# A change to a kernel

A Trainium2 kernel in raw Bass. Each change is traced through the code before it is run; then its result is given, and at the end why.

## The inputs

From the reference program:

~~~python
kernel_name = 'mk_lm_tower_d1_tok_ids768_r4_acb811'
~~~

The reference program's inputs, by name, type and shape:

~~~text
x: int32 [64, 128]
itok_BS_0_1003: int32 [64, 128]
itok_BS_0_5: int32 [64, 128]
mask_BS_i1_0: int32 [64, 128]
L0_tok_problem_table: float32 [12504, 192]
L0_tok_skill_table: float32 [254, 192]
L0_tok_correct_table: float32 [6, 192]
L0_tok_segment_table: float32 [3, 192]
L0_tok_pe: float32 [128, 192]
L0_tok_combine_w: float32 [1, 5]
L0_tok_combine_b: float32 [1]
L0_attn_qkv_w: float32 [2304, 192]
L0_attn_qkv_b: float32 [2304]
L0_attn_proj_w: float32 [192, 768]
L0_attn_proj_b: float32 [192]
L0_ffn_ln1_g: float32 [192]
L0_ffn_ln1_b: float32 [192]
L0_ffn_qkv_w: float32 [192, 576]
L0_ffn_qkv_b: float32 [576]
L0_ffn_proj_w: float32 [192, 192]
L0_ffn_proj_b: float32 [192]
L0_ffn_ln2_g: float32 [192]
L0_ffn_ln2_b: float32 [192]
L0_ffn_gate_w: float32 [192, 8]
L0_ffn_w1: float32 [8, 192, 768]
L0_ffn_b1: float32 [8, 768]
L0_ffn_w2: float32 [8, 768, 192]
L0_ffn_b2: float32 [8, 192]
~~~

## The kernel

This version passes the check below. Parts that the changes do not touch are left out, as marked.

~~~python
from contextlib import ExitStack, contextmanager
import numpy as np
import concourse.bass as bass
from concourse import mybir
F32 = mybir.dt.float32
F16 = mybir.dt.float16
I32 = mybir.dt.int32
U32 = mybir.dt.uint32
ALU = mybir.AluOpType
ACT = mybir.ActivationFunctionType
AX = mybir.AxisListType.X
P = 128
D = 192
DB = D - P
HEADS = 12
HALF = 384
# ... lines 17 to 23 stand in the diff
GROUP = 4
def wait(eng, sem, value):
    if not (isinstance(value, int) and value <= 0):
        eng.wait_ge(sem, value)
def waits_apart(eng, over, *waits):
    waits = [(sem, value if isinstance(value, int) else eng.to_reg(value)) for sem, value in waits]
    eng.wait_ge(*over)
    for sem, value in waits:
        wait(eng, sem, value)
def pipeline(eng, n_seq, turn, alone=1, unroll=2):
    def one_turn(t, place):
        def run(step, behind, *args):
            s = t - behind
            if not isinstance(t, int) or 0 <= s < n_seq:
                step(s, (place - behind) % unroll, *args)
# ... lines 39 to 60 left out
def build(nc, A, out):
    n_seq = A["x"].shape[1]
    S_ALL = n_seq * D
    with ExitStack() as whole:
        def sb(name, shape, dt, ctx=whole):
            return ctx.enter_context(nc.sbuf_tensor(name, shape, dt))
        def sem(name):
            return whole.enter_context(nc.semaphore(name))
# ... lines 69 to 74 left out
        pairs = [whole.enter_context(nc.psum_tensor(f"banks{i}", [P, 2, 512], F32)) for i in range(4)]
# ... lines 76 to 89 left out
def phases(nc, A, out, h_all, ident, ident16, ones_rows, neg_low, half_pow, pairs, sb, sem, n_seq):
    psum = [pairs[i // 2][:, i % 2, :] for i in range(8)]
    with ExitStack() as later:
# ... lines 93 to 95 left out
        given = SecondWeights(kept, sem, n_seq)
# ... lines 97 to 106 left out
def first_attention(nc, A, h_all, ident, ident16, ones_rows, neg_low, half_pow, pairs, given, route, sb, sem, n_seq):
# ... lines 108 to 111 left out
    SCALE = float(HD) ** -0.5 / W2
# ... lines 113 to 128 left out
    rows = [[sb(f"{n}_rows{u}", [P, D], F32) for u in range(2)] for n in ("problem", "skill", "pair")]
# ... lines 130 to 167 left out
    bank_w = [pairs[2][:, u, :] for u in range(2)]
# ... lines 169 to 182 left out
    weights_ready = sem("a_weights_ready")
# ... lines 184 to 225 left out
    with block:
        @block.sync
        def _(sp):
# ... lines 229 to 235 left out
            for m in range(sizes[3]):
                at = n_corr * m
# ... lines 238 to 293 left out
        def _(act):
# ... lines 295 to 309 left out
            def take_qk(s, u, j):
                act.wait_ge(part_filled[j], s + 1)
                wait(act, scores_filled[j // 2], s - 1)
                dst, scale = ((q, -SCALE), (k, 1.0))[j % 2]
                nc.scalar.activation(dst[u][:, HALF * (j // 2):HALF * (j // 2 + 1)], bank_w[j % 2][:, 0:HALF], ACT.Copy,
                                     scale=scale).then_inc(qk_ready[j], 1)
# ... lines 316 to 355 left out
        def _(dve):
# ... lines 357 to 454 left out
            def ot_low(t, u, j):
                dve.wait_ge(ot_hi_ready[j], t + 1)
                c = slice(3 * j, 3 * j + 3)
                nc.vector.tensor_tensor(ot_lo[:, c, :].rearrange("p c k -> p (c k)"), bank_o[j][:, 0:HALF],
                                        ot_hi[:, c, :].rearrange("p c k -> p (c k)"), ALU.subtract).then_inc(ot_lo_ready[j], 1)
            def add_output(t, u):
                dve.wait_ge(out_filled, t + 1)
                dve.wait_ge(bias_added, t + 1)
                nc.vector.scalar_tensor_tensor(h_all[:, seq(t)], bank_o[0][:, 0:D], 1.0 / W2, h_all[:, seq(t)],
                                               ALU.mult, ALU.add).then_inc(h_ready, 1)
# ... lines 465 to 468 left out
            dve.wait_ge(weights_ready, 1)
            to_lo(w_qk.a_lo[:], stage[:, 0, :], w_qk.a_hi[:]).then_inc(split_step, 1)
            dve.wait_ge(weights_ready, 2)
            to_lo(w_qk.b_lo[0:DB, :], stage[0:DB, 1, :], w_qk.b_hi[0:DB, :]).then_inc(split_step, 1)
            dve.wait_ge(weights_ready, 5)
# ... lines 474 to 477 left out
            nc.vector.tensor_tensor(bias_out[:], bank_o[0][:, 0:D], bias_out[:], ALU.add).then_inc(split_step, 1)
            dve.wait_ge(weights_ready, 7)
# ... lines 480 to 506 left out
        def _(pe):
# ... lines 508 to 516 left out
            def transpose_y(s, u):
# ... lines 518 to 521 left out
                nc.tensor.transpose(bank_w[0][:, P:2 * P], y[u][:, P:2 * P], ident[:]).then_inc(xt_filled, 1)
# ... lines 523 to 609 left out
class SecondWeights:
# ... lines 611 to 618 left out
        self.norm1 = sb("u_norm1", [P, 4], F32)
        self.norm2 = sb("u_norm2", [P, 4], F32)
        self.bv = sb("u_bv_col", [P, 2], F32)
        self.expert_no = sb("u_expert_no", [P, N_EXP], F32)
        self.token_rows = sb("u_token_rows", [P, n_seq], F32)
        self.loaded = sem("b_loaded")
    def load(self, nc, sp, A, route):
# ... lines 626 to 643 left out
        sp.dma_start(self.expert_no[:], A["expert_no"].partition_broadcast(P)).then_inc(done, 16)
# ... lines 645 to 647 left out
def second_attention(nc, A, h_all, ident, ident16, ones_rows, half_pow, pairs, given, route, mix, table, sb, sem, n_seq):
# ... lines 649 to 652 left out
    SCALE = float(HD) ** -0.5 / (W_SCALE * W_SCALE)
# ... lines 654 to 656 left out
    w_p = given.wp
    w_g = Split(sb, "u_g", N_EXP)
    gain1 = sb("u_gain1", [P, 2], F32)
# ... lines 660 to 662 left out
    bg_hi = sb("u_bg_hi", [33, N_EXP], F16)
    bqk_hi = sb("u_bqk_hi", [97, QK], F16)
    bv = sb("u_bv", [P, 2], F32)
    def ring(name, shape, dt, n=2):
# ... lines 667 to 675 stand in the diff
    xt = ring("u_xt", [P, 4, P], F16)
    q = ring("u_q", [P, CH * P], F32)
    k = ring("u_k", [P, CH * P], F32)
    v_hi = ring("u_v_hi", [P, HEADS, VW], F16)
    v_lo = ring("u_v_lo", [P, HEADS, HD], F16)
    low = ring("u_low", [P, 2, 3], F32)
    prob = ring("u_prob", [P, 2, 3, P], F32)
    pt_hi = ring("u_pt_hi", [P, 2, HALF], F16)
    pt_lo = ring("u_pt_lo", [P, 2, HALF], F16)
# ... lines 685 to 687 left out
    x1 = ring("u_x1_", [P, D], F32)
    stats2 = ring("u_stats2_", [P, 6], F32)
    moments2 = ring("u_moments2_", [P, 2], F32)
    var_eps = ring("u_var_eps", [P, 1], F32)
    rstd2 = ring("u_rstd2_", [P, 1], F32)
    z2 = ring("u_z2_", [P, D], F32)
# ... lines 694 to 708 stand in the diff
    all_ones = sb("u_all_ones", [P, P], F16)
    counted = ring("u_counted", [P, 2, N_EXP], F32)
    place = ring("u_place", [P, N_EXP], F32)
    picked_place = sb("u_picked_place", [P, N_EXP], F32)
    slot_f = ring("u_slot_f", [P, 2], F32)
    slot_now = ring("u_slot_now", [P, 2], I32)
    bank_st = pairs[0:2]
# ... lines 716 to 721 stand in the diff
    hi_ready = sem("b_hi_ready")
    bias_made = sem("b_bias_made")
    bv_made = sem("b_bv_made")
# ... lines 725 to 727 left out
    weights_ready = sem("b_weights_ready")
    consts_ready = sem("b_consts_ready")
    stats1_ready = sem("b_stats1_ready")
# ... lines 731 to 737 stand in the diff
    z_lo_ready = sem("b_z_lo_ready")
    xt_filled = sem("b_xt_filled")
    xt_ready = sem("b_xt_ready")
# ... lines 741 to 759 left out
    x1_ready = sem("b_x1_ready")
    h_ready = sem("b_h_ready")
    stats2_ready = sem("b_stats2_ready")
    moments2_ready = sem("b_moments2_ready")
    eps2_ready = sem("b_eps2_ready")
    rstd2_ready = sem("b_rstd2_ready")
# ... lines 766 to 777 stand in the diff
    e2_ready = sem("b_e2_ready")
    den_ready = sem("b_den_ready")
    gate_ready = sem("b_gate_ready")
    marked = sem("b_marked")
    atf_ready = sem("b_atf_ready")
    picked_ready = sem("b_picked_ready")
# ... lines 784 to 788 left out
    slot_ready = sem("b_slot_ready")
    slot_now_ready = sem("b_slot_now_ready")
    queued = [sem(f"b_queued{u}") for u in range(4)]
# ... lines 792 to 797 stand in the diff
    def capped(t, more):
        return n_seq if isinstance(t, int) and t + more >= n_seq else t + more + 1
    block = nc.Block()
    with block:
        @block.sync
        def _(sp):
# ... lines 804 to 806 left out
            for a in range(TILE // P):
                sp.dma_start(route.total[route.tokens + a * P:route.tokens + (a + 1) * P, :], mix.padding[:, a, 0:D]).then_inc(mix.total_set, 16)
            with sp.Fori(0, n_seq) as t:
                sp.wait_ge(h_ready, t + 1)
                sp.dma_start(route.total[bass.ds(P * t, P), :], h_all[:, seq(t)]).then_inc(mix.total_set, 16)
            table.pad_queues(sp, route, mix)
            for e in range(mix.EARLY):
                sp.wait_ge(mix.lo_ready, 3 * e + 3)
                sp.wait_ge(mix.folded, N_EXP)
                mix.load(sp, A, mix.STAGES + e)
# ... lines 817 to 834 stand in the diff
            def add_x1(t, u):
                pool.wait_ge(x1_ready, t + 1)
                nc.gpsimd.tensor_tensor(h_all[:, seq(t)], h_all[:, seq(t)], x1[u % 2][:], ALU.add).then_inc(h_ready, 1)
            def gap_of(t, u):
                pool.wait_ge(top_ready, t + 1)
# ... lines 840 to 854 stand in the diff
                wait(pool, count_filled, t - 1)
                nc.gpsimd.tensor_tensor(picked_any[u % 2][:], picked[u % 2][:, 0, :], picked[u % 2][:, 1, :], ALU.add).then_inc(any_ready, 1)
            def places(t, u):
                pool.wait_ge(count_out, t + 1)
# ... lines 859 to 893 stand in the diff
                pool.wait_ge(queued[u], 8 * n_seq)
        @block.scalar
        def _(act):
            act.wait_ge(given.loaded, given.LOADS)
            act.wait_ge(gain_ready, 4)
            for w, st, gain in ((w_qk, given.qk, gain1), (w_v, given.v, gain1), (w_g, given.g, gain2)):
                for i, dst in enumerate((w.a_hi, w.b_hi)):
                    nc.scalar.activation(dst[:], st[:, i, :], ACT.Copy, scale=gain[:, i:i + 1]).then_inc(hi_ready, 1)
            def z_high(s, u):
                act.wait_ge(z_ready, s + 1)
# ... lines 904 to 906 left out
            def z2_high(t, u):
                act.wait_ge(z2_ready, t + 1)
                wait(act, queued[u], 8 * (t - u))
# ... lines 910 to 913 left out
            def take_xt(s, u):
# ... lines 915 to 918 left out
                nc.scalar.copy(xt[u % 2][:].rearrange("p c k -> p (c k)"), bank_w[0].bitcast(F16)[:, 0:4 * P]).then_inc(xt_ready, 1)
            def take_q(s, u):
# ... lines 921 to 923 left out
                nc.scalar.activation(q[u % 2][:], bank_w[0][:, 0:HALF], ACT.Copy, scale=-SCALE).then_inc(q_ready, 1)
            def take_k(s, u):
# ... lines 926 to 928 left out
                nc.scalar.activation(k[u % 2][:], bank_w[1][:, 0:HALF], ACT.Copy, scale=1.0).then_inc(k_ready, 1)
            def v_high(s, u):
# ... lines 931 to 933 left out
                nc.scalar.copy(v_hi[u % 2][:, :, 0:HD], bank_w[0][:, 0:D].rearrange("p (h d) -> p h d", d=HD)).then_inc(v_hi_ready, 1)
# ... lines 935 to 950 left out
            def take_xm(t, u):
                act.wait_ge(xm_filled, t + 1)
                wait(act, logits_filled, t)
                nc.scalar.copy(xm[:].rearrange("p k t -> p (k t)"), bank_w[1].bitcast(F16)[:, 0:3 * P]).then_inc(xm_ready, 1)
            def counts(t, u):
                act.wait_ge(count_filled, t + 1)
                wait(act, running_ready, t - 1)
# ... lines 958 to 965 stand in the diff
                run(second_exp, 6)
                run(take_ot, 4)
                run(take_xm, 5)
# ... lines 969 to 980 left out
            pipeline(act, n_seq, turn, AHEAD + 2, 4)
# ... lines 982 to 985 left out
        def _(dve):
# ... lines 987 to 989 left out
            ones = [(o_norm[:, D:D + 1], 1.0)] + [(v_hi[u][:, :, HD:VW], W_SCALE) for u in range(2)]
            ones += [(parts[u][:, NB - 1, i:i + 1], 1.0) for u in range(2) for i in (0, 32)]
            for dst, value in zeros:
                nc.vector.memset(dst, value).then_inc(zeroed, 1)
            dve.wait_ge(zeroed, len(zeros))
            for dst, value in ones:
                nc.vector.memset(dst, value).then_inc(zeroed, 1)
            dve.wait_ge(given.loaded, given.LOADS)
            for i in range(2):
                nc.vector.tensor_scalar(gain1[:, i:i + 1], given.norm1[:, 2 * i:2 * i + 1], W_SCALE, None, ALU.mult).then_inc(gain_ready, 1)
                nc.vector.tensor_scalar(gain2[:, i:i + 1], given.norm2[:, 2 * i:2 * i + 1], W_SCALE, None, ALU.mult).then_inc(gain_ready, 1)
            dve.wait_ge(gain_ready, 4)
            dve.wait_ge(bv_made, 1)
            nc.vector.tensor_tensor(bv[:, 0:1], bank_e[:, 0:1], given.bv[:, 0:1], ALU.add).then_inc(bv_ready, 1)
            nc.vector.tensor_tensor(bv[0:DB, 1:2], bank_e[0:DB, 1:2], given.bv[0:DB, 1:2], ALU.add).then_inc(bv_ready, 1)
            dve.wait_ge(bias_made, 1)
            for r in (64, 96):
                for i in range(2):
                    c = slice(i * HALF, (i + 1) * HALF)
                    nc.vector.tensor_tensor(given.qk_b[r:r + 1, c], bank_w[i][r:r + 1, 0:HALF], given.qk_b[r:r + 1, c], ALU.add
                                            ).then_inc(split_step, 1)
            for r in (0, 32):
                nc.vector.tensor_scalar(bg[r:r + 1, :], bank_o[r:r + 1, 0:N_EXP], W_SCALE, None, ALU.mult).then_inc(split_step, 1)
            dve.wait_ge(split_step, 6)
            for r in (64, 96):
                nc.vector.tensor_scalar(bqk_hi[r:r + 1, :], given.qk_b[r:r + 1, :], W_SCALE, None, ALU.mult).then_inc(split_step, 1)
# ... lines 1016 to 1019 left out
            nc.vector.scalar_tensor_tensor(w_qk.b_lo[96:97, :], given.qk_b[96:97, :], W_SCALE, bqk_hi[96:97, :], ALU.mult,
                                           ALU.subtract).then_inc(split_step, 1)
            nc.vector.tensor_copy(bias_g[0:1, :], bg_hi[0:1, :]).then_inc(split_step, 1)
            nc.vector.tensor_tensor(bias_g[32:33, :], bg[32:33, :], bg_hi[32:33, :], ALU.subtract).then_inc(split_step, 1)
            n_hi = 0
            for w, st, gain in ((w_qk, given.qk, gain1), (w_v, given.v, gain1), (w_g, given.g, gain2)):
                for i, (lo, hi, n) in enumerate(((w.a_lo, w.a_hi, P), (w.b_lo, w.b_hi, P if w is w_g else DB))):
                    n_hi += 1
                    dve.wait_ge(hi_ready, n_hi)
                    nc.vector.scalar_tensor_tensor(lo[0:n, :], st[0:n, i, :], gain[0:n, i:i + 1], hi[0:n, :],
                                                   ALU.mult, ALU.subtract).then_inc(split_step, 1)
            dve.wait_ge(out_bias_made, 1)
            nc.vector.tensor_tensor(w_p[64:65, 1, :], bank_o[64:65, 0:D], given.p_b[64:65, :], ALU.add).then_inc(split_step, 1)
            nc.vector.tensor_scalar(tokens[:], given.token_rows[:], 0.5, -float(TILE), ALU.mult, ALU.add).then_inc(tokens_ready, 1)
            dve.wait_ge(zeroed, len(zeros) + len(ones))
            dve.wait_ge(mix.consts_loaded, mix.CONSTS)
            nc.vector.tensor_scalar(mix.padding[:, :, D], mix.rest[:], 0.5, float(route.tokens), ALU.mult, ALU.add).then_inc(tokens_ready, 1)
            dve.wait_ge(split_step, 21)
            nc.vector.memset(stats1[0][:], 0.0).then_inc(weights_ready, 1)
            dve.wait_ge(weights_ready, 1)
            def first_stats(s, u):
                waits_apart(dve, (weights_ready, 1), (moments1_ready, s - 1))
                nc.vector.bn_stats(stats1[u % 2][:], h_all[:, seq(s)]).then_inc(stats1_ready, 1)
            def first_moments(s, u):
                waits_apart(dve, (weights_ready, 1), (stats1_ready, s + 1), (z_ready, s - 1), (scale1_ready, s - 1))
                nc.vector.bn_aggr(moments1[u % 2][:], stats1[u % 2][:]).then_inc(moments1_ready, 1)
            def make_z(s, u):
                dve.wait_ge(scale1_ready, s + 1)
                wait(dve, x1_ready, s - 3)
                wait(dve, z_lo_ready, s - 3)
                nc.vector.tensor_scalar(z[u][:], h_all[:, seq(s)], moments1[u % 2][:, 0:1], scale1[u % 2][:, 1:2],
                                        ALU.subtract, ALU.mult).then_inc(z_ready, 1)
            def z_low(s, u):
                dve.wait_ge(z_hi_ready, s + 1)
                hi, lo = hi_lo(u)
                nc.vector.tensor_tensor(lo, z[u][:], hi, ALU.subtract).then_inc(z_lo_ready, 1)
            def v_low(s, u):
                dve.wait_ge(v_hi_ready, s + 1)
                nc.vector.tensor_tensor(v_lo[u % 2][:], bank_w[0][:, 0:D].rearrange("p (h d) -> p h d", d=HD),
                                        v_hi[u % 2][:, :, 0:HD], ALU.subtract).then_inc(v_lo_ready, 1)
# ... lines 1060 to 1065 left out
            def pt_low(t, u, j):
                dve.wait_ge(pt_hi_ready[j], t + 1)
                nc.vector.tensor_tensor(pt_lo[j][:], bank_st[j][:, :, 0:HALF], pt_hi[j][:], ALU.subtract).then_inc(pt_lo_ready[j], 1)
            o_view = bank_o[:, 0:HEADS * VW].rearrange("p (h d) -> p h d", d=VW)
            def row_sums(t, u):
# ... lines 1071 to 1073 left out
                nc.vector.reciprocal(recip[:], o_view[:, :, HD]).then_inc(recip_ready, 1)
# ... lines 1075 to 1079 left out
            def make_x1(t, u):
                dve.wait_ge(out_filled, t + 1)
                dve.wait_ge(undo_ready, t + 1)
                wait(dve, h_ready, t - 1)
                nc.vector.scalar_tensor_tensor(x1[u % 2][:], z[u][:], undo[u][:, 0:1], bank_e[:, 0:D], ALU.mult, ALU.add
                                               ).then_inc(x1_ready, 1)
            def second_stats(t, u):
                waits_apart(dve, (weights_ready, 1), (x1_ready, t + 1), (moments2_ready, t - 1))
                nc.vector.bn_stats(stats2[u % 2][:], x1[u % 2][:]).then_inc(stats2_ready, 1)
            def second_moments(t, u):
                waits_apart(dve, (weights_ready, 1), (stats2_ready, t + 1), (z2_ready, t - 1))
                nc.vector.bn_aggr(moments2[u % 2][:], stats2[u % 2][:]).then_inc(moments2_ready, 1)
            def make_z2(t, u):
                w = u % 2
                dve.wait_ge(rstd2_ready, t + 1)
                wait(dve, z2_lo_ready, t - 1)
                nc.vector.tensor_scalar(z2[w][:], x1[w][:], moments2[w][:, 0:1], rstd2[w][:, 0:1],
                                        ALU.subtract, ALU.mult).then_inc(z2_ready, 1)
            def z2_low(t, u):
                dve.wait_ge(z2_hi_ready, t + 1)
                row = rows[u][:, 0:D].bitcast(F16)
# ... lines 1101 to 1127 stand in the diff
                wait(dve, slot_now_ready, t - 1)
                for i in range(2):
                    wait(dve, slot_ready, 2 * t + i)
                    nc.vector.tensor_tensor_reduce(picked_place[:], picked[w][:, i, :], place[w][:], 1.0, 0.0, ALU.mult, ALU.add,
# ... lines 1132 to 1143 stand in the diff
                run(normalise, 7)
                run(make_z2, 8)
                run(pt_low, 6, 1)
                run(pt_low, 6, 0)
# ... lines 1148 to 1154 left out
            pipeline(dve, n_seq, turn, AHEAD + 2, 4)
            dve.wait_ge(running_ready, n_seq)
            dve.wait_ge(mix.folded, N_EXP)
            nc.vector.tensor_tensor(mix.b1[:], bank_e[:, 2 * P:2 * P + N_EXP * HC], mix.b1_raw[:], ALU.add)
# ... lines 1159 to 1162 left out
        def _(pe):
            def mm(dst, lhsT, rhs, start, stop):
                return nc.tensor.matmul(dst, lhsT, rhs, start=start, stop=stop)
            pe.wait_ge(given.loaded, given.LOADS)
            ln1_b, ln2_b = given.norm1, given.norm2
            for c, m in ((0, P), (1, DB)):
                d = slice(c * P, c * P + m)
                mm(bank_e[0:m, c:c + 1], given.v[:, 0, d], ln1_b[:, 1:2], True, False)
                last = mm(bank_e[0:m, c:c + 1], given.v[0:DB, 1, d], ln1_b[0:DB, 3:4], False, True)
            last.then_inc(bv_made, 1)
            for r in (64, 96):
                for i in range(2):
                    c = slice(i * HALF, (i + 1) * HALF)
                    mm(bank_w[i][r:r + 1, 0:HALF], ln1_b[:, 1:2], given.qk[:, 0, c], True, False)
                    mm(bank_w[i][r:r + 1, 0:HALF], ln1_b[0:DB, 3:4], given.qk[0:DB, 1, c], False, True)
            for r in (0, 32):
                mm(bank_o[r:r + 1, 0:N_EXP], ln2_b[:, 1:2], given.g[:, 0, :], True, False)
                last = mm(bank_o[r:r + 1, 0:N_EXP], ln2_b[0:DB, 3:4], given.g[0:DB, 1, :], False, True)
            last.then_inc(bias_made, 1)
            pe.wait_ge(bv_ready, 2)
            pe.wait_ge(split_step, 6)
# ... lines 1184 to 1190 stand in the diff
                dst = bank_w[0].bitcast(F16)
                x = parts[u % 2]
                for i, b in ((0, 0), (1, 3)):
                    nc.tensor.transpose(dst[:, i * P:(i + 1) * P], x[:, b:b + 2, :].rearrange("p c k -> p (c k)"), ident16[:])
                for i, b in ((2, 2), (3, 2), (2, 5), (3, 6)):
                    r = slice(0, DB) if b == 2 else slice(DB, P)
# ... lines 1197 to 1200 left out
            def project(s, u, i):
                if i == 0:
                    pe.wait_ge(xt_ready, s + 1)
# ... lines 1204 to 1210 stand in the diff
                    col = slice((CH * i + c) * P, (CH * i + c + 1) * P)
                    dst = bank_w[i][:, c * P:(c + 1) * P]
                    for n, (x_part, w_part) in enumerate(w_qk.passes(*first, col, c_)):
                        last = mm(dst, w_part, x_part, n == 0, n == 4)
                last.then_inc((q_filled, k_filled)[i], 1)
            def project_v(s, u):
                pe.wait_ge(q_ready, s + 1)
                first, c_ = x_parts(u)
                for n, (x_part, w_part) in enumerate(w_v.passes(*first, slice(0, D), c_)):
                    last = mm(bank_w[0][:, 0:D], x_part, w_part, n == 0, n == 4)
# ... lines 1221 to 1254 left out
            def fold(t, u):
                if isinstance(t, int) and FOLD_AT <= t < FOLD_AT + N_EXP:
                    wait(pe, x1_ready, t)
                    mix.fold(nc, pe, bank_e, given.norm2, t - FOLD_AT)
            def transpose_o(t, u):
                pe.wait_ge(o_ready, t + 1)
                wait(pe, x1_ready, t)
                transpose_x(bank_e, o_norm).then_inc(ot_filled, 1)
            def project_out(t, u):
                pe.wait_ge(ot_ready, t + 1)
                mm(bank_e[:, 0:D], ot[:, 0:P], w_p[:, 0, :], True, False)
                mm(bank_e[:, 0:D], ot[:, P:2 * P], w_p[:, 1, :], False, True).then_inc(out_filled, 1)
# ... lines 1267 to 1273 stand in the diff
                    last = nc.tensor.transpose(dst[:, k * P:(k + 1) * P], rows[u][:, k * DB:(k + 1) * DB].bitcast(F16), ident16[:])
                last.then_inc(xm_filled, 1)
            def gate_logits(t, u):
                pe.wait_ge(xm_ready, t + 1)
                for n, (x_part, w_part) in enumerate(w_g.passes(xm[:, 0, :], xm[:, 1, :], xm[:, 2, :], slice(0, N_EXP))):
                    mm(bank_w[1][:, LOGITS], x_part, w_part, n == 0, False)
# ... lines 1280 to 1286 stand in the diff
                mm(bank_w[1][:, at0 + N_EXP:at0 + 2 * N_EXP], all_ones[:], picked_any[u % 2][:], True, True).then_inc(count_filled, 1)
            def turn(run):
                run(project_v, 1)
# ... lines 1290 to 1306 left out
            pe.wait_ge(x1_ready, n_seq)
# ... lines 1308 to 1310 left out
        self.tokens = n_seq * P
# ... lines 1312 to 1316 left out
class Mixture:
    STAGES = 5
    EARLY = 2
    AHEAD = N_EXP - STAGES
# ... lines 1321 to 1371 left out
    CONSTS = 16 * 6
    def split_high(self, nc, act, e):
        act.wait_ge(self.raw_loaded[e % self.STAGES], self.loads(e))
        u, c = e % self.STAGES, slice(e * HID, (e + 1) * HID)
        nc.scalar.activation(self.w1.a_hi[:, c], self.raw1[u][:, 0, :], ACT.Copy, scale=self.gain[:, 0:1]).then_inc(self.hi_ready, 1)
        nc.scalar.activation(self.w1.b_hi[:, c], self.raw1[u][:, 1, :], ACT.Copy, scale=self.gain[:, 1:2]).then_inc(self.hi_ready, 1)
        nc.scalar.activation(self.w2_hi[:, e * HC:(e + 1) * HC, :], self.raw2[u][:], ACT.Copy, scale=W_SCALE).then_inc(self.hi_ready, 1)
    def split_low(self, nc, dve, e):
        u, c, cc = e % self.STAGES, slice(e * HID, (e + 1) * HID), slice(e * HC, (e + 1) * HC)
        dve.wait_ge(self.hi_ready, 3 * e + 3)
        nc.vector.scalar_tensor_tensor(self.w1.a_lo[:, c], self.raw1[u][:, 0, :], self.gain[:, 0:1], self.w1.a_hi[:, c],
                                       ALU.mult, ALU.subtract).then_inc(self.lo_ready, 1)
        nc.vector.scalar_tensor_tensor(self.w1.b_lo[:, c], self.raw1[u][:, 1, :], self.gain[:, 1:2], self.w1.b_hi[:, c],
                                       ALU.mult, ALU.subtract).then_inc(self.lo_ready, 1)
        nc.vector.scalar_tensor_tensor(self.w2_lo[:, cc, :], self.raw2[u][:], W_SCALE, self.w2_hi[:, cc, :],
                                       ALU.mult, ALU.subtract).then_inc(self.lo_ready, 1)
# ... lines 1388 to 1396 left out
class TileTable:
# ... lines 1398 to 1431 left out
    def make(self, nc, dve, route, mix, bank, spread_out):
# ... lines 1433 to 1445 left out
        nc.vector.tensor_scalar(self.first_start[:], mix.start[:], 1.0 - TILE, None, ALU.add).then_inc(self.prepared, 1)
# ... lines 1447 to 1473 left out
    def spread(self, nc, pe, bank, spread_out, ident):
# ... lines 1475 to 1478 left out
def experts(nc, A, ident, ident16, half_pow, psum, route, mix, table, out, sb, sem):
# ... lines 1480 to 1482 left out
    META = D
    def ring(name, shape, dt, n=2):
        return [sb(f"{name}{u}", shape, dt) for u in range(n)]
# ... lines 1486 to 1488 left out
    is_first = sb("is_first", [P, A2], F32)
    more = sb("more", [P, A2], F32)
    gate = ring("gate", [P, A2], F32, 4)
# ... lines 1492 to 1502 left out
    more_ready = sem("c_more_ready")
    dest_ready = sem("c_dest_ready")
    meta_ready = sem("c_meta_ready")
# ... lines 1506 to 1526 left out
    with block:
        @block.sync
        def _(sp):
            sp.wait_ge(table_ready, 3)
            def load(j, u):
# ... lines 1532 to 1535 left out
                wait(sp, meta_ready, j - 1)
# ... lines 1537 to 1552 left out
        def _(pool):
            def targets(j, u):
                waits_apart(pool, (table_ready, 3), (x_loaded[u % 2], 8 * (j - u % 2) + 16), (y_stored, 32 * (j - 3)))
                nc.gpsimd.tensor_copy(dest[u][:], x_rows[u % 2][:, :, META]).then_inc(dest_ready, 1)
            def scatter(j, u):
                waits_apart(pool, (table_ready, 3), (dest_ready, j + 1), (y_ready, j + 1), (y_stored, 32 * j))
                for a in range(A2):
                    nc.gpsimd.indirect_dma_start(
                        out=route.total, out_offset=bass.IndirectOffsetOnAxis(ap=dest[u][:, a:a + 1].bitcast(U32), axis=0),
                        in_=y_out[u % 2][:, a, :], in_offset=None, compute_op=ALU.add).then_inc(y_stored, 16)
# ... lines 1563 to 1568 left out
        def _(act):
# ... lines 1570 to 1584 left out
            def gelu(j, u, c):
# ... lines 1586 to 1588 left out
                nc.scalar.activation(hf[c][:], bank_h[(HC * u + c) % DEPTH][:, 0:TILE], ACT.Gelu,
                                     bias=mix.b1[:, bass.ds(expert[u] * HC + c, 1)], scale=1.0 / W_SCALE).then_inc(gelu_ready, 1)
# ... lines 1591 to 1609 left out
            act.dma_start(out_rows[HALF_OUT:route.tokens, :].rearrange("(p k) d -> p (k d)", p=P),
                          route.total[HALF_OUT:route.tokens, :].rearrange("(p k) d -> p (k d)", p=P)).then_inc(out_stored, 16)
            act.wait_ge(out_stored, 32)
        @block.vector
        def _(dve):
# ... lines 1615 to 1619 left out
            def h_low(j, u, c):
                dve.wait_ge(h_hi_ready, j * HC + c + 1)
                nc.vector.tensor_tensor(h_lo[c][:], hf[c][:], h_hi[c][:], ALU.subtract).then_inc(h_lo_ready, 1)
            def gates_of(j, u):
                x = x_rows[u % 2]
                waits_apart(dve, (table_ready, 3), (x_loaded[u % 2], 8 * (j - u % 2) + 16))
# ... lines 1626 to 1634 stand in the diff
                nc.vector.scalar_tensor_tensor(y_sum[:], bank_y[u % 2][:, 0:A2 * D].rearrange("p (a d) -> p a d", d=D), 1.0 / W_SCALE,
                                               mix.b2[:, bass.ds(expert[u], 1), :].to_broadcast([P, A2, D]), ALU.mult, ALU.add
                                               ).then_inc(y_sum_ready, 1)
            def gate_y(j, u):
                dve.wait_ge(y_sum_ready, j + 1)
                dve.wait_ge(meta_ready, j + 1)
                wait(dve, y_stored, 32 * (j - 1))
                nc.vector.tensor_tensor(y_out[u % 2][:], y_sum[:], gate[u][:].unsqueeze(2).to_broadcast([P, A2, D]), ALU.mult
# ... lines 1643 to 1746 left out
~~~

## The check

Each version is built for the chip and then run in the instruction-level simulator with its race detector on. The run must end, and the outputs must be finite and agree with the reference within bounds. A version can fail by a data race, a semaphore race, a deadlock, NaN or inf, wrong values, a read of memory that it has not written, or a refusal by the build. The simulator fills memory that was never written with NaN and refuses most reads of bytes that still belong to an earlier tile. The race detector takes semaphore waits and drains, with what follows from them, as order. Queue order serves between TensorE's matmuls and transposes, except in the row-tile case below; on another engine it does not order a compute instruction's write after an earlier compute instruction's read, whatever the distance. It also counts as data races, when nothing orders them, two engines on one PSUM bank and 32-partition quadrant, reads included; two matmuls from different row tiles of one tiling mode into one bank and quadrant; and two Pool instructions in which different Q7 cores both read or both write the same 16 partitions, the cores being counted from each operand's start partition. A wait on an engine's compute instruction covers its earlier compute instructions. Most reads of SBUF or PSUM bytes last written under another tensor's name are refused, padding included.

## Change 1, to the kernel above

~~~diff
--- before.py
+++ after.py
@@ -17,7 +17,7 @@
 W_SCALE = 64.0
 LN_EPS = 1e-5
 N_EXP = 8
-ROW = D + 4
+ROW = D + 5
 HID = 768
 HC = HID // P
 TILE = 256
@@ -667,9 +667,8 @@
         return [sb(f"{name}{u}", shape, dt) for u in range(n)]
     stats1 = ring("u_stats1_", [P, 6], F32)
     moments1 = ring("u_moments1_", [P, 2], F32)
-    spread = ring("u_spread", [P, 2], F32)
-    scale1 = ring("u_scale1_", [P, 2], F32)
-    back = ring("u_back", [P, 1], F32)
+    spread = ring("u_spread", [P, 3], F32)
+    scale1 = ring("u_scale1_", [P, 3], F32)
     undo = ring("u_undo", [P, 1], F32, 4)
     z = ring("u_z", [P, D], F32, 4)
     parts = ring("u_parts", [P, NB, DB], F16)
@@ -694,15 +693,13 @@
     rows = ring("u_rows", [P, ROW], F32, 4)
     xm = sb("u_xm", [P, 3, P], F16)
     tokens = sb("u_tokens", [P, n_seq], F32)
-    first_gate = sb("u_first_gate", [P, 1], F32)
-    logits = sb("u_logits", [P, N_EXP], F32)
     top = sb("u_top", [P, 8], F32)
     at = sb("u_at", [P, 8], U32)
-    atf = sb("u_atf", [P, 2], F32)
     gap = sb("u_gap", [P, 1], F32)
-    e2 = sb("u_e2", [P, 1], F32)
     den = sb("u_den", [P, 1], F32)
-    both_pow = sb("u_both_pow", [P, 2], F32)
+    slope = sb("u_slope", [P, 3], F32)
+    offset = sb("u_offset", [P, 3], F32)
+    powers = sb("u_powers", [P, 3], F32)
     picked = ring("u_picked", [P, 2, N_EXP], F32)
     picked_any = ring("u_picked_any", [P, N_EXP], F16)
     before = sb("u_before", [P, P], F16)
@@ -716,6 +713,7 @@
     bank_w = [pairs[2][:, u, :] for u in range(2)]
     bank_o, bank_e = (pairs[3][:, u, :] for u in range(2))
     LOGITS = slice(2 * P, 2 * P + N_EXP)
+    NUMBERS, FIRST, SECOND = slice(D + 1, D + 3), slice(D + 3, D + 4), slice(D + 4, D + 5)
     COUNTS = slice(2 * P + 2 * N_EXP, 2 * P + 4 * N_EXP)
     zeroed = sem("b_zeroed")
     gain_ready = sem("b_gain_ready")
@@ -731,7 +729,6 @@
     moments1_ready = sem("b_moments1_ready")
     spread_ready = sem("b_spread_ready")
     scale1_ready = sem("b_scale1_ready")
-    back_ready = sem("b_back_ready")
     undo_ready = sem("b_undo_ready")
     z_ready = sem("b_z_ready")
     z_hi_ready = sem("b_z_hi_ready")
@@ -766,12 +763,10 @@
     z2_ready = sem("b_z2_ready")
     z2_hi_ready = sem("b_z2_hi_ready")
     z2_lo_ready = sem("b_z2_lo_ready")
-    first_gate_ready = sem("b_first_gate_ready")
     tokens_ready = sem("b_tokens_ready")
     xm_filled = sem("b_xm_filled")
     xm_ready = sem("b_xm_ready")
     logits_filled = sem("b_logits_filled")
-    logits_out = sem("b_logits_out")
     top_ready = sem("b_top_ready")
     at_ready = sem("b_at_ready")
     gap_ready = sem("b_gap_ready")
@@ -792,6 +787,7 @@
     def seq(s):
         return bass.ts(s, D)
     AHEAD = 3
+    CONSTS = 8
     FOLD_AT = 3
     def hi_lo(u):
         return (parts[u % 2][:, b:b + 3, :].rearrange("p c k -> p (c k)") for b in (0, 3))
@@ -817,18 +813,15 @@
         @block.gpsimd
         def _(pool):
             def first_scale(s, u):
-                waits_apart(pool, (consts_ready, 3), (moments1_ready, s + 1), (z_ready, s - 1))
-                nc.gpsimd.tensor_scalar(spread[u % 2][:, 0:1], moments1[u % 2][:, 1:2], LN_EPS, None, ALU.add).then_inc(spread_ready, 1)
-                nc.gpsimd.tensor_scalar(spread[u % 2][:, 1:2], moments1[u % 2][:, 1:2], 1.0 + LN_EPS, LN_EPS * LN_EPS, ALU.mult, ALU.add
-                                        ).then_inc(spread_ready, 1)
-                pool.wait_ge(spread_ready, 2 * s + 2)
-                nc.gpsimd.tensor_tensor(scale1[u % 2][:], spread[u % 2][:], both_pow[:], ALU.pow).then_inc(scale1_ready, 1)
-                waits_apart(pool, (consts_ready, 3), (scale1_ready, s + 1), (x1_ready, s - 3))
-                nc.gpsimd.tensor_tensor(back[u % 2][:], spread[u % 2][:, 1:2], scale1[u % 2][:, 1:2], ALU.mult).then_inc(back_ready, 1)
-                pool.wait_ge(back_ready, s + 1)
-                nc.gpsimd.tensor_tensor(undo[u][:], back[u % 2][:], scale1[u % 2][:, 0:1], ALU.mult).then_inc(undo_ready, 1)
+                waits_apart(pool, (consts_ready, CONSTS), (moments1_ready, s + 1), (z_ready, s - 1))
+                nc.gpsimd.scalar_tensor_tensor(spread[u % 2][:], slope[:], moments1[u % 2][:, 1:2], offset[:], ALU.mult, ALU.add
+                                               ).then_inc(spread_ready, 1)
+                pool.wait_ge(spread_ready, s + 1)
+                nc.gpsimd.tensor_tensor(scale1[u % 2][:], spread[u % 2][:], powers[:], ALU.pow).then_inc(scale1_ready, 1)
+                waits_apart(pool, (consts_ready, CONSTS), (scale1_ready, s + 1), (x1_ready, s - 3))
+                nc.gpsimd.tensor_tensor(undo[u][:], scale1[u % 2][:, 2:3], scale1[u % 2][:, 0:1], ALU.mult).then_inc(undo_ready, 1)
             def second_scale(t, u):
-                waits_apart(pool, (consts_ready, 3), (moments2_ready, t + 1), (z2_ready, t - 1))
+                waits_apart(pool, (consts_ready, CONSTS), (moments2_ready, t + 1), (z2_ready, t - 1))
                 nc.gpsimd.tensor_scalar(var_eps[u % 2][:], moments2[u % 2][:, 1:2], LN_EPS, None, ALU.add).then_inc(eps2_ready, 1)
                 pool.wait_ge(eps2_ready, t + 1)
                 nc.gpsimd.tensor_tensor(rstd2[u % 2][:], var_eps[u % 2][:], half_pow[:], ALU.pow).then_inc(rstd2_ready, 1)
@@ -840,15 +833,16 @@
                 wait(pool, e2_ready, t)
                 nc.gpsimd.tensor_tensor(gap[:], top[:, 1:2], top[:, 0:1], ALU.subtract).then_inc(gap_ready, 1)
             def expert_numbers(t, u):
-                waits_apart(pool, (consts_ready, 3), (at_ready, t + 1), (picked_ready, 2 * t))
-                nc.gpsimd.tensor_copy(atf[:], at[:, 0:2]).then_inc(atf_ready, 1)
+                waits_apart(pool, (consts_ready, CONSTS), (at_ready, t + 1), (queued[u], 8 * (t - u)))
+                nc.gpsimd.tensor_copy(rows[u][:, NUMBERS], at[:, 0:2]).then_inc(atf_ready, 1)
+            def take_token(t, u):
+                waits_apart(pool, (consts_ready, CONSTS), (queued[u], 8 * (t - u)))
+                nc.gpsimd.tensor_copy(rows[u][:, D:D + 1], tokens[:, bass.ds(t, 1)]).then_inc(marked, 1)
             def one_hot(t, u):
                 w = u % 2
-                waits_apart(pool, (consts_ready, 3), (atf_ready, t + 1), (slot_ready, 2 * t - 2), (queued[u], 8 * (t - u)))
-                nc.gpsimd.tensor_copy(rows[u][:, D:D + 1], tokens[:, bass.ds(t, 1)]).then_inc(marked, 1)
-                nc.gpsimd.tensor_copy(rows[u][:, D + 1:D + 2], atf[:, 0:1]).then_inc(marked, 1)
+                waits_apart(pool, (consts_ready, CONSTS), (atf_ready, t + 1), (slot_ready, 2 * t - 2))
                 for i in range(2):
-                    nc.gpsimd.tensor_scalar(picked[w][:, i, :], given.expert_no[:], atf[:, i:i + 1], None, ALU.is_equal
+                    nc.gpsimd.tensor_scalar(picked[w][:, i, :], given.expert_no[:], rows[u][:, D + 1 + i:D + 2 + i], None, ALU.is_equal
                                             ).then_inc(picked_ready, 1)
             def either(t, u):
                 pool.wait_ge(picked_ready, 2 * t + 2)
@@ -859,35 +853,46 @@
                 wait(pool, running_ready, t)
                 wait(pool, slot_ready, 2 * t - 2)
                 nc.gpsimd.tensor_tensor(place[u % 2][:], counted[u % 2][:, 0, :], route.running[:], ALU.add).then_inc(place_ready, 1)
+            def count_up(t, u):
                 pool.wait_ge(place_ready, t + 1)
                 nc.gpsimd.tensor_tensor(route.running[:], route.running[:], counted[u % 2][:, 1, :], ALU.add).then_inc(running_ready, 1)
+            def take_slots(t, u):
+                w = u % 2
+                waits_apart(pool, (consts_ready, CONSTS), (slot_ready, 2 * t + 2), (queued[(u + 2) % 4], 8 * (t - 2 - (u + 2) % 4) + 32))
+                nc.gpsimd.tensor_copy(slot_now[w][:], slot_f[w][:]).then_inc(slot_now_ready, 1)
             def enqueue(t, u):
                 w = u % 2
-                waits_apart(pool, (consts_ready, 3), (slot_ready, 2 * t + 2), (queued[(u + 2) % 4], 8 * (t - 2 - (u + 2) % 4) + 32))
-                nc.gpsimd.tensor_copy(slot_now[w][:], slot_f[w][:]).then_inc(slot_now_ready, 1)
-                waits_apart(pool, (consts_ready, 3), (slot_now_ready, t + 1), (marked, 2 * t + 2), (z2_lo_ready, t + 1),
-                            (gate_ready, 2 * t + 2))
+                waits_apart(pool, (consts_ready, CONSTS), (slot_now_ready, t + 1), (marked, t + 1), (z2_lo_ready, t + 1), (e2_ready, t + 1),
+                            (gate_ready, t + 1))
                 for i in range(2):
                     nc.gpsimd.indirect_dma_start(
                         out=route.x_queue, out_offset=bass.IndirectOffsetOnAxis(ap=slot_now[w][:, i:i + 1].bitcast(U32), axis=0),
                         in_=rows[u][:, :], in_offset=None).then_inc(queued[u], 16)
-            nc.gpsimd.memset(both_pow[:], -0.5).then_inc(consts_ready, 1)
+            nc.gpsimd.memset(slope[:], 1.0 + LN_EPS).then_inc(consts_ready, 1)
+            nc.gpsimd.memset(offset[:], LN_EPS * LN_EPS).then_inc(consts_ready, 1)
+            nc.gpsimd.memset(powers[:], -0.5).then_inc(consts_ready, 1)
             nc.gpsimd.memset(all_ones[:], 1.0).then_inc(consts_ready, 1)
-            pool.wait_ge(consts_ready, 2)
+            pool.wait_ge(consts_ready, 4)
+            nc.gpsimd.memset(slope[:, 0:1], 1.0).then_inc(consts_ready, 1)
+            nc.gpsimd.memset(offset[:, 0:1], LN_EPS).then_inc(consts_ready, 1)
+            nc.gpsimd.memset(powers[:, 2:3], 0.5).then_inc(consts_ready, 1)
             nc.gpsimd.affine_select(out=before[:], in_=all_ones[:], compare_op=ALU.is_gt, fill=0.0, base=0,
                                     pattern=[[1, P]], channel_multiplier=-1).then_inc(consts_ready, 1)
             pool.wait_ge(given.loaded, given.LOADS)
             pool.wait_ge(tokens_ready, 2)
-            pool.wait_ge(consts_ready, 3)
+            pool.wait_ge(consts_ready, CONSTS)
             def turn(run):
                 run(add_x1, 5)
                 run(first_scale, 0)
                 run(second_scale, 4)
                 run(expert_numbers, 5)
                 run(gap_of, 5)
+                run(take_token, 5)
                 run(one_hot, 5)
                 run(places, 6)
+                run(count_up, 6)
                 run(either, 5)
+                run(take_slots, 7)
                 run(enqueue, 7)
             pipeline(pool, n_seq, turn, AHEAD + 2, 4)
             for u in range(4):
@@ -958,8 +963,8 @@
                 nc.scalar.copy(counted[u % 2][:].rearrange("p a e -> p (a e)"), bank_w[1][:, COUNTS]).then_inc(count_out, 1)
             def second_exp(t, u):
                 act.wait_ge(gap_ready, t + 1)
-                wait(act, gate_ready, 2 * t)
-                nc.scalar.activation(e2[:], gap[:], ACT.Exp).then_inc(e2_ready, 1)
+                wait(act, queued[u], 8 * (t - u))
+                nc.scalar.activation(rows[u][:, SECOND], gap[:], ACT.Exp, scale=1.0 / W_SCALE).then_inc(e2_ready, 1)
             act.wait_ge(weights_ready, 1)
             def turn(run):
                 run(v_high, 2)
@@ -1101,27 +1106,19 @@
                 nc.vector.tensor_tensor(row[:, P:2 * P], z2[u % 2][:, 0:P], row[:, 0:P], ALU.subtract)
                 nc.vector.tensor_tensor(row[:, 2 * P + DB:3 * P], z2[u % 2][:, P:D], row[:, 2 * P:2 * P + DB], ALU.subtract
                                         ).then_inc(z2_lo_ready, 1)
-            def take_logits(t, u):
-                dve.wait_ge(logits_filled, t + 1)
-                wait(dve, at_ready, t)
-                nc.vector.tensor_scalar(logits[:], bank_w[1][:, LOGITS], 1.0 / W_SCALE, None, ALU.mult).then_inc(logits_out, 1)
+            logits = bank_w[1][:, LOGITS]
             def largest(t, u):
-                waits_apart(dve, (weights_ready, 1), (logits_out, t + 1), (gap_ready, t))
-                nc.vector.max(top[:], logits[:]).then_inc(top_ready, 1)
+                waits_apart(dve, (weights_ready, 1), (logits_filled, t + 1), (gap_ready, t))
+                nc.vector.max(top[:], logits).then_inc(top_ready, 1)
             def largest_at(t, u):
                 waits_apart(dve, (weights_ready, 1), (top_ready, t + 1), (atf_ready, t))
-                nc.vector.max_index(at[:], top[:], logits[:]).then_inc(at_ready, 1)
+                nc.vector.max_index(at[:], top[:], logits).then_inc(at_ready, 1)
+            def both(t, u):
+                waits_apart(dve, (weights_ready, 1), (e2_ready, t + 1), (gate_ready, t))
+                nc.vector.tensor_scalar(den[:], rows[u][:, SECOND], 1.0, None, ALU.add).then_inc(den_ready, 1)
             def gates(t, u):
-                waits_apart(dve, (weights_ready, 1), (e2_ready, t + 1), (first_gate_ready, t))
-                nc.vector.tensor_scalar(den[:], e2[:], 1.0, None, ALU.add).then_inc(den_ready, 1)
-                dve.wait_ge(den_ready, t + 1)
-                wait(dve, gate_ready, 2 * t)
-                nc.vector.reciprocal(first_gate[:], den[:]).then_inc(first_gate_ready, 1)
-                dve.wait_ge(first_gate_ready, t + 1)
-                wait(dve, queued[u], 8 * (t - u))
-                nc.vector.tensor_tensor(rows[u][:, D + 2:D + 3], first_gate[:], e2[:], ALU.mult).then_inc(gate_ready, 1)
-                dve.wait_ge(gate_ready, 2 * t + 1)
-                nc.vector.tensor_tensor(rows[u][:, D + 3:ROW], first_gate[:], rows[u][:, D + 2:D + 3], ALU.subtract).then_inc(gate_ready, 1)
+                waits_apart(dve, (weights_ready, 1), (den_ready, t + 1), (queued[u], 8 * (t - u)))
+                nc.vector.reciprocal(rows[u][:, FIRST], den[:]).then_inc(gate_ready, 1)
             def slots(t, u):
                 w = u % 2
                 dve.wait_ge(place_ready, t + 1)
@@ -1132,12 +1129,12 @@
                                                    slot_f[w][:, i:i + 1]).then_inc(slot_ready, 1)
             def turn(run):
                 run(make_x1, 8)
-                run(take_logits, 9)
                 run(second_stats, 8)
                 run(largest, 9)
                 run(second_moments, 8)
                 run(largest_at, 9)
                 run(slots, 11)
+                run(both, 10)
                 run(gates, 10)
                 run(row_sums, 7)
                 run(make_z, 4)
@@ -1184,7 +1181,7 @@
             mm(bank_o[64:65, 0:D], bv[:, 0:1], w_p[:, 0, :], True, False)
             mm(bank_o[64:65, 0:D], bv[0:DB, 1:2], w_p[0:DB, 1, :], False, True).then_inc(out_bias_made, 1)
             pe.wait_ge(weights_ready, 1)
-            pe.wait_ge(consts_ready, 3)
+            pe.wait_ge(consts_ready, CONSTS)
             def transpose_z(s, u):
                 pe.wait_ge(z_lo_ready, s + 1)
                 wait(pe, v_lo_ready, s)
@@ -1204,7 +1201,7 @@
                 else:
                     pe.wait_ge(xt_ready, s + 1)
                     wait(pe, k_ready, s)
-                    wait(pe, logits_out, s - AHEAD)
+                    wait(pe, at_ready, s - AHEAD)
                     wait(pe, count_out, s - AHEAD - 1)
                 first, c_ = x_parts(u)
                 for c in range(CH):
@@ -1267,7 +1264,7 @@
             def transpose_z2(t, u):
                 pe.wait_ge(z2_lo_ready, t + 1)
                 pe.wait_ge(k_ready, capped(t, AHEAD))
-                wait(pe, logits_out, t)
+                wait(pe, at_ready, t)
                 wait(pe, count_out, t - 1)
                 dst = bank_w[1].bitcast(F16)
                 for k in range(3):
@@ -1280,7 +1277,7 @@
                 mm(bank_w[1][:, LOGITS], ones_rows[:], bias_g[:], False, True).then_inc(logits_filled, 1)
             def count(t, u):
                 pe.wait_ge(any_ready, t + 1)
-                pe.wait_ge(logits_out, capped(t, 1))
+                pe.wait_ge(at_ready, capped(t, 1))
                 wait(pe, count_out, t)
                 at0 = COUNTS.start
                 mm(bank_w[1][:, at0:at0 + N_EXP], before[:], picked_any[u % 2][:], True, True)
@@ -1626,9 +1623,9 @@
                 nc.vector.tensor_tensor(is_first[:], x[:, :, META + 1], t_e[:, bass.ds(j, 1)].to_broadcast([P, A2]), ALU.is_equal
                                         ).then_inc(first_known, 1)
                 dve.wait_ge(first_known, j + 1)
-                nc.vector.tensor_tensor(more[:], x[:, :, META + 3], is_first[:], ALU.mult).then_inc(more_ready, 1)
+                nc.vector.tensor_tensor(more[:], x[:, :, META + 4], is_first[:], ALU.max).then_inc(more_ready, 1)
                 dve.wait_ge(more_ready, j + 1)
-                nc.vector.tensor_tensor(gate[u][:], x[:, :, META + 2], more[:], ALU.add).then_inc(meta_ready, 1)
+                nc.vector.tensor_tensor(gate[u][:], x[:, :, META + 3], more[:], ALU.mult).then_inc(meta_ready, 1)
             def add_b2(j, u):
                 dve.wait_ge(chunk_used, HC * j + HC)
                 wait(dve, y_ready, j)
~~~

### Trace

1. Hunks in order.
 - ROW goes from D+4 to D+5, so a queue row is 197 floats.
 - `spread` and `scale1` become [P,3]; `back` goes.
 - `first_gate`, `logits`, `atf`, `e2` and `both_pow` go; `slope`, `offset` and `powers` come.
 - Slices NUMBERS (193:195), FIRST (195) and SECOND (196) come.
 - Semaphores `back_ready`, `first_gate_ready` and `logits_out` go; CONSTS = 8 comes.
 - Pool: `first_scale` is shortened, the expert numbers go into `rows`, and `take_token`, `count_up` and `take_slots` are split off. `enqueue` has new counts and there are eight constant writes.
 - ACT: `second_exp` writes `rows[u][:, SECOND]`.
 - DVE: `largest` and `largest_at` read bank_w[1]; `both` and `gates` are separate.
 - PE: CONSTS, and `at_ready` in place of `logits_out` three times.
 - Experts: `more` uses max, `gate` uses mult, at columns META+4 and META+3.

2. Does `first_scale` still give the same numbers? Column 0 of spread is 1.0*var+eps. Columns 1 and 2 are (1+eps)*var+eps². Powers are -0.5, -0.5, 0.5. `make_z` reads column 1, as before. Old `back` was v*v^-0.5 = v^0.5, which is now column 2, so undo = v^0.5*(var+eps)^-0.5. The values agree. The operands are all SBUF, legal for Pool, which cannot reach PSUM.

3. Are the constants ordered? Four full memsets count to 4, and `pool.wait_ge(consts_ready, 4)` precedes the three column memsets and `affine_select`, which reads `all_ones`. The total is 4+3+1 = 8 = CONSTS. Pool waits for 8 before the loop and PE waits for 8, so no reader meets a half-written constant.

4. Ring reuse in `first_scale`, s=2, slot 0. Spread(2) follows spread(0), read by scale1(0), and Pool has waited `scale1_ready`. Scale1(2) overwrites what undo(0) read. Undo(0) has no wait of its own in this helper, but at s=1 Pool waits `spread_ready` for 2, a later Pool instruction, and that wait covers undo(0). `make_z`(0) is closed by `z_ready` s-1 = 1. `undo[0]` at s=4 waits `x1_ready` 1, which is make_x1(0). Moments1 is overwritten only after `scale1_ready` s-1, which covers the earlier spread. Each core keeps its own 16 partitions here. Closed.

5. Logits in PSUM: is the bank free of others until `at_ready`? For t=5, `gate_logits`(5) signals `logits_filled` 6. `largest` waits for 6, `largest_at` waits `top_ready` 6, and both read bank_w[1].
 - `count`(4) waits `at_ready` 6.
 - `project` k for s=9 waits `at_ready` s-3 = 6.
 - `transpose_z2`(6) waits `at_ready` 6.
 - ACT's `counts` and `take_k` follow PE fills that have those waits.
 The last trip, count(n_seq-1), is capped to n_seq. The neighbours `take_xm` and `gate_logits` come before the fill. No bank collision remains.

6. Are those operands legal? The slice is 8 fp32 elements, dense, read only. The Trainium skill's PSUM page lets VectorE read PSUM at any dtype, and takes the MATCH_VALUE_LOAD + FIND_INDEX_8 pair out of its one-PSUM-input count. `top` is in SBUF anyway. The logits stay scaled by 64, and ordering and matching do not depend on that. `second_exp` applies 1/W_SCALE to the gap, which is at most 0, so e2 lies in (0,1].

7. Can the later release of the bank close a cycle? `count`(t) now needs largest_at(t+1), DVE turn t+10, which needs expert_numbers(t) and gap_of(t), Pool turn t+5. But count(t) already needs either(t), which stands later in that same Pool turn. In DVE turn t+10 the instructions before it are make_x1(t+2), second_stats(t+2), largest(t+1) and second_moments(t+2). Make_x1(t+2) stood before `take_logits` too, and the statistics need only x1(t+2) and z2(t).
 `gap_of`(t) needs e2(t-1), ACT turn t+5. That needs gap(t-1) and queue use t-5.
 `project`(s) needs at(s-4), hence gap_of(s-5) in Pool turn s, needing e2(s-6) in ACT turn s. At s=9: at(5), gap_of(4), e2(3). Pool turn 9 before gap_of(4) needs moments1(9), moments2(5) and at(4), none made from k(9). PE order and part of ACT's are left out; the printed dependencies form no loop.

8. Row columns, u = t%4, t=6, u=2. `expert_numbers`, `take_token`, `second_exp` and `gates` each wait `queued[2]` 8*(6-2) = 32, both DMAs of t=2 complete. The full count of 16 each means landed, by the Trainium skill's DMA page. `enqueue` waits `marked` 7, `z2_lo_ready` 7, `e2_ready` 7 and `gate_ready` 7, one increment per trip each. NUMBERS has no wait of its own there. `one_hot`(6) on Pool has already waited `atf_ready` 7, before this issue. All of columns 192 to 196 are written before the DMA reads 197 floats.

9. Other readers of those columns. `one_hot` takes D+1+i as its scalar after `atf_ready`. `both`(6) reads SECOND after e2. The next writer, at t=10, waits for t=6's DMA, itself issued after the gate and so after `both`. `den` is rewritten after `gate_ready` t and read after `den_ready` t+1. `gap` is rewritten after `e2_ready` t, and `at` after `atf_ready` t. `picked[w]` at t waits `slot_ready` 2t-2. The Pool read either(t-2) is covered by either(t-1)'s wait for `picked_ready` 2t, whose one_hot(t-1) came after it.

10. `count_up`(t) waits `place_ready` t+1, so the read of `running` precedes its write; places(t+1) waits `running_ready` t+1. `take_slots` has the old waits (`slot_ready` 2t+2, and both DMAs of t-2), so `slot_now` is not overwritten under a DMA. The turn order keeps `take_slots` directly before `enqueue`.

11. Experts. With gate1 = 1/(1+e2), the first expert gets max(e2,1)*gate1 = gate1. The second gets max(e2,0)*gate1. META+3 is FIRST and META+4 is SECOND, as written. `meta_ready` follows both reads, so `load` still protects x_rows. Padding creation is left out. Its printed uses are columns 0:D and D, and the passing code already needed zero gates there.

12. Space changes by a few tens of bytes per partition.

13. Weighing: no fault was met on any printed line. The riskiest new access is DVE's direct read of bank_w[1] in `largest_at`, closed by `pe.wait_ge(at_ready, capped(t, 1))` and its two companions. What remains is whether the builder takes Pool's `scalar_tensor_tensor` and the extra wait registers. The forecast is that the version passes.

Verdict before the run: it passes the check (chance of passing: 83 in 100).

### Result

The version was refused by the build.

~~~text
ValueError: I-3265: Engine Pool is invalid for TensorScalarPtr instruction. Must be DVE. A scalar_tensor_tensor runs only on the Vector engine (DVE), and the compiler refuses the program. Use nc.vector.scalar_tensor_tensor
  line 39, in one_turn: turn(run)
  line 886, in turn: run(first_scale, 0)
  line 38, in run: step(s, (place - behind) % unroll, *args)
  line 817, in first_scale: nc.gpsimd.scalar_tensor_tensor(spread[u % 2][:], slope[:], moments1[u % 2][:, 1:2], offset[:], ALU.mult, ALU.add
~~~

## Trying a fix

Step 13 left open whether the builder takes Pool's `scalar_tensor_tensor`. I-3265 answers it: Engine Pool is invalid for that TensorScalarPtr instruction, reached from line 886 `run(first_scale, 0)` at line 817. Step 2 checked only that the operands were in SBUF. No other printed Pool line uses it.

~~~diff
--- before.py
+++ after.py
@@ -698,6 +698,4 @@
     gap = sb("u_gap", [P, 1], F32)
     den = sb("u_den", [P, 1], F32)
-    slope = sb("u_slope", [P, 3], F32)
-    offset = sb("u_offset", [P, 3], F32)
     powers = sb("u_powers", [P, 3], F32)
     picked = ring("u_picked", [P, 2, N_EXP], F32)
@@ -788,5 +786,5 @@
         return bass.ts(s, D)
     AHEAD = 3
-    CONSTS = 8
+    CONSTS = 4
     FOLD_AT = 3
     def hi_lo(u):
@@ -815,7 +813,8 @@
             def first_scale(s, u):
                 waits_apart(pool, (consts_ready, CONSTS), (moments1_ready, s + 1), (z_ready, s - 1))
-                nc.gpsimd.scalar_tensor_tensor(spread[u % 2][:], slope[:], moments1[u % 2][:, 1:2], offset[:], ALU.mult, ALU.add
-                                               ).then_inc(spread_ready, 1)
-                pool.wait_ge(spread_ready, s + 1)
+                nc.gpsimd.tensor_scalar(spread[u % 2][:, 0:1], moments1[u % 2][:, 1:2], LN_EPS, None, ALU.add).then_inc(spread_ready, 1)
+                nc.gpsimd.tensor_scalar(spread[u % 2][:, 1:3], moments1[u % 2][:, 1:2].to_broadcast([P, 2]), 1.0 + LN_EPS,
+                                        LN_EPS * LN_EPS, ALU.mult, ALU.add).then_inc(spread_ready, 1)
+                pool.wait_ge(spread_ready, 2 * s + 2)
                 nc.gpsimd.tensor_tensor(scale1[u % 2][:], spread[u % 2][:], powers[:], ALU.pow).then_inc(scale1_ready, 1)
                 waits_apart(pool, (consts_ready, CONSTS), (scale1_ready, s + 1), (x1_ready, s - 3))
@@ -869,11 +868,7 @@
                         out=route.x_queue, out_offset=bass.IndirectOffsetOnAxis(ap=slot_now[w][:, i:i + 1].bitcast(U32), axis=0),
                         in_=rows[u][:, :], in_offset=None).then_inc(queued[u], 16)
-            nc.gpsimd.memset(slope[:], 1.0 + LN_EPS).then_inc(consts_ready, 1)
-            nc.gpsimd.memset(offset[:], LN_EPS * LN_EPS).then_inc(consts_ready, 1)
             nc.gpsimd.memset(powers[:], -0.5).then_inc(consts_ready, 1)
             nc.gpsimd.memset(all_ones[:], 1.0).then_inc(consts_ready, 1)
-            pool.wait_ge(consts_ready, 4)
-            nc.gpsimd.memset(slope[:, 0:1], 1.0).then_inc(consts_ready, 1)
-            nc.gpsimd.memset(offset[:, 0:1], LN_EPS).then_inc(consts_ready, 1)
+            pool.wait_ge(consts_ready, 2)
             nc.gpsimd.memset(powers[:, 2:3], 0.5).then_inc(consts_ready, 1)
             nc.gpsimd.affine_select(out=before[:], in_=all_ones[:], compare_op=ALU.is_gt, fill=0.0, base=0,
~~~

Both replacements are the immediate `tensor_scalar` that Pool ran before the change; only the broadcast input is new there. Two increments per sequence match the wait for 2s+2. Two full memsets, one column memset and `affine_select` make CONSTS 4, and `slope` and `offset` have no other printed reader. The numbers are unchanged. The main risk is a second fault that the refusal hid, in the direct PSUM reads or the new row waits. Chance of passing: 80 in 100.

The patched version passed the check.

The run confirms that Pool takes two immediate `tensor_scalar` calls, one with a broadcast input and a two-column output, which is new there as well, and that counts, waits and values pass the check; the patched version was not run on a chip. It cures the fault and gives up the single fused step with `slope` and `offset`, while the shortened `undo` stays. "Step 2 checked only that the operands were in SBUF" holds for legality alone: step 2 also checked the formula.

## Why change 1 failed

The rule that decides the case comes from the build's message: a `scalar_tensor_tensor` belongs to the Vector engine, wherever its operands lie. Before the change, `first_scale` was safe because it built its two columns from separate `tensor_scalar` calls with immediate constants, a kind that Pool takes. The refusal comes while the program is built, so the failing run tested no count, value or race.

On a chip. The build refuses this version, so no program exists and nothing reaches a chip.

The trace in hindsight. Step 2 went wrong where it wrote "The operands are all SBUF, legal for Pool, which cannot reach PSUM": the memory of the operands does not settle whether Pool takes the instruction. Step 13 named the right doubt but gave it too little weight, and forecast a pass.

The printed code gave a strong hint. Every other `scalar_tensor_tensor` shown is on `nc.vector`, while the compute calls printed on `nc.gpsimd` before the change are `tensor_tensor`, `tensor_scalar`, `tensor_copy`, `memset` and `affine_select`. Among the printed lines, this was the one instruction kind new to its engine.

Step 2's arithmetic stands, and the patched version computes the same numbers. Step 3's total of 4+3+1 = 8 was right for the version it traced; the patched version has 4. Step 9's `picked[w]` argument stands too: the `slot_ready` 2t-2 that it names covers the DVE reads in `slots`, and the printed count matmuls read `picked_any`, not `picked`.

Step 11's clause that the passing code already needed zero gates in the padding has no support in the printed lines. They set the target column D of `mix.padding` to `0.5 * mix.rest + route.tokens`, and the printed output copy stops at `route.tokens`; the values of `mix.rest` are not printed. This had no part in the refusal.

To carry over. When a change merges Pool arithmetic into a fused instruction, check that the engine accepts that instruction kind as well as its operand memory; `scalar_tensor_tensor` must be issued on the Vector engine.
